# A change to a kernel

A Trainium2 kernel in raw Bass. Each change is traced through the code before it is run; then its result is given, and at the end why.

## The inputs

From the reference program:

~~~python
kernel_name = 'mk_adj_preln_d4_adj_r2_d8c0f4'
~~~

The reference program's inputs, by name, type and shape:

~~~text
x: float32 [4096, 256]
adj: int32 [4096, 4096]
L0_gnn_W: float32 [256, 256]
L0_gnn_a: float32 [512, 1]
L1_gnn_W_self: float32 [256, 256]
L1_gnn_b_self: float32 [256]
L1_gnn_W_nb: float32 [256, 256]
L1_gnn_b_nb: float32 [256]
L1_gnn_W_comb: float32 [512, 256]
L1_gnn_b_comb: float32 [256]
L2_gnn_W_w: float32 [256, 256]
L2_gnn_W_b: float32 [256]
L2_gnn_a: float32 [64, 1]
L3_gnn_W: float32 [256, 256]
L3_gnn_a1: float32 [256]
L3_gnn_a2: float32 [256]
~~~

## The kernel

This version passes the check below. Parts that the changes do not touch are left out, as marked.

~~~python
from contextlib import ExitStack
import numpy as np
import concourse.bass as bass
from concourse import mybir
ALU = mybir.AluOpType
ACT = mybir.ActivationFunctionType
AX = mybir.AxisListType
F32, BF16 = mybir.dt.float32, mybir.dt.bfloat16
I32, I16, U32 = mybir.dt.int32, mybir.dt.int16, mybir.dt.uint32
ds = bass.ds
P = 128
N = 4096
D = 256
T = N // P
JB = N // P
KC = D // P
# ... lines 17 to 23 stand in the diff
    def __init__(self, index, heads, bias):
        self.index, self.heads, self.bias = index, heads, bias
        self.att = heads > 0
        self.own = 0 if heads else D
        self.sums = heads * (D // heads + 1) if heads else D + 1
# ... lines 29 to 35 stand in the diff
        self.nc, self.name, self.all = nc, name, []
        self.apart = self.one("apart")
        self.vln = self.one("vln")
# ... lines 39 to 41 left out
        self.hT = self.one("hT")
        self.o_ps = self.one("o_ps")
        self.o = self.one("o")
# ... lines 45 to 50 stand in the diff
        return self.all[-1]
    def two(self, what):
        return [self.one(f"{what}{p}") for p in range(2)]
# ... lines 54 to 68 left out
        self.base = self.one("base")
# ... lines 70 to 83 left out
class LayerSems(Sems):
    def __init__(self, nc, name):
# ... lines 86 to 89 left out
        self.cs = self.one("cs")
        self.mx = self.one("mx")
        self.abps = self.one("abps")
        self.ab_cp = self.one("ab_cp")
        self.y = self.one("y")
        self.ye = self.one("ye")
        self.own_in = self.two("own_in")
        self.maskf_in = self.one("maskf_in")
        self.masks_in = self.one("masks_in")
        self.acc_done = self.two("acc_done")
        self.acc_free = self.two("acc_free")
        self.idx = self.two("idx")
        self.row_cp = self.two("row_cp")
# ... lines 103 to 108 stand in the diff
        self.e = self.two("e")
        self.pv = self.two("pv")
        self.row_in = self.two("row_in")
        self.by_pool = self.row_in
def build(nc, A, out):
    with ExitStack() as ctx:
        def sb(name, shape, dt=F32):
            return ctx.enter_context(nc.sbuf_tensor(name, shape, dt))
        table = [nc.dram_tensor(f"table{l.index}", [N, l.row], F32, kind="Internal").ap() for l in LAYERS]
        own_d = [A["x"]] + [nc.dram_tensor(f"own{l.index}", [N, D + l.own], F32, kind="Internal").ap()
                            for l in LAYERS[1:]]
        block_d = nc.dram_tensor("block_masks", [(T + 1) * MAXB * P, W], BF16, kind="Internal").ap()
        identf = sb("identf", [P, P])
        identb = sb("identb", [P, 4, P], BF16)
# ... lines 123 to 125 left out
        zrow = sb("zrow", [1, 512], BF16)
        wp = [sb(f"wp{l.index}", [P, KC, l.cols]) for l in LAYERS]
        brow = [sb(f"brow{l.index}", [1, l.cols]) if l.bias else None for l in LAYERS]
        raw = [sb(f"raw{i}", [P, KC, D]) for i in range(4)]
        rawT = [sb(f"rawT{i}", [P, KC, D]) for i in range(2)]
        comb = sb("comb", [P, 2 * KC, D])
        bcol = sb("bcol", [P, 2, KC])
# ... lines 133 to 139 stand in the diff
        nblk = sb("nblk", [1, 4], I32)
        arena = sb("arena", [P, 2, MAXB * 2 * ROW])
        flat = arena[:, :, :].rearrange("p a b -> p (a b)")
        at = [0]
        def carve(words, dt, pattern=None, **k):
            v = flat[:, at[0]:at[0] + words].bitcast(dt)
            at[0] += words
            return v.rearrange(pattern, **k) if pattern else v
        MT = P + 2
        maskN = [carve(N // 2, BF16) for _ in range(2)]
        maskT = [carve(JB * MT // 2, BF16, "p (b m) -> p b m", b=JB) for _ in range(2)]
        onehot = [carve(N // 2, BF16, "p (k b) -> p k b", b=JB) for _ in range(2)]
        slots = carve(N // 2, I16, "p (k b) -> p k b", b=JB)
        assert at[0] <= 2 * MAXB * 2 * ROW
        flag = sb("flag", [P, JB], BF16)
        cum = sb("cum", [P, JB])
        rank = sb("rank", [P, JB])
        rank16 = sb("rank16", [P, 2, JB], I16)
# ... lines 158 to 164 stand in the diff
        rowsc = [sb(f"rowsc{k}", [P, T * 8]) for k in range(2)]
        rows = [sb(f"rows_{c}", [P, ROW]) for c in range(2)]
        idx = [sb(f"idx_{c}", [P, 1], I32) for c in range(2)]
# ... lines 168 to 174 stand in the diff
        prob = [sb(f"prob_{c}", [P, 8, P]) for c in range(2)]
# ... lines 176 to 181 stand in the diff
        mhalf = sb("mhalf", [P, 1])
        rstd = sb("rstd", [P, 1])
        hc = sb("hc", [P, D])
# ... lines 185 to 188 left out
        bank = [ctx.enter_context(nc.psum_tensor(f"bank{i}", [P, 512], F32)) for i in range(8)]
        z = [bank[0:2], bank[2:4]]
        acc = bank[4:6]
        tpb, opb = bank[6], bank[7]
# ... lines 193 to 216 stand in the diff
            eng.sem_inc(S.apart, 1)
        def blocks_of(eng, t):
# ... lines 219 to 231 stand in the diff
                pool.wait_ge(S.vln, t * 3 + 3 + 1)
                nc.gpsimd.tensor_tensor(rstd[:, :], veps[:, :], mhalf[:, :], ALU.pow).then_inc(S.rstd, 1)
            return step
        def add_up(pool, S, l):
            def step(t, p, i):
                pool.wait_ge(S.o, t + 2)
                pool.wait_ge(S.hs, t + 2)
                nc.gpsimd.tensor_tensor(hsum[:, 0:l.sums], hsum[:, 0:l.sums], tab[p][:, 0:l.sums], ALU.add)\
                  .then_inc(S.hs, 1)
            return step
        def turn(pe, S):
            def step(t, p, i):
                pe.wait_ge(S.hc, t + 2)
                pe.wait_ge(S.hT, t + 1)
                for k in range(KC):
                    last = nc.tensor.transpose(tpb[:, k * P:(k + 1) * P], hc[:, k * P:(k + 1) * P], identf[:, :])
                last.then_inc(S.hT_ps, 1)
            return step
        def turn_out(act, S):
            def step(t, p, i):
                act.wait_ge(S.hT_ps, t + 2)
                act.wait_ge(S.o_ps, t + 1)
                nc.scalar.activation(hT[:, :, :].rearrange("p k i -> p (k i)"), tpb[:, 0:D], ACT.Relu)\
                  .then_inc(S.hT, 1)
            return step
        def project(pe, S, l):
            def step(t, p, i):
                pe.wait_ge(S.hT, t + 2)
                pe.wait_ge(S.o, t + 1)
                o = opb[:, 0:l.cols]
                for k in range(KC):
                    last = nc.tensor.matmul(o, hT[:, k, :], wp[l.index][:, k, :], start=(k == 0),
                                            stop=(k == KC - 1 and not l.bias))
                if l.bias:
                    last = nc.tensor.matmul(o, onesf[0:1, :], brow[l.index][:, :], start=False, stop=True)
                last.then_inc(S.o_ps, 1)
            return step
        def project_out(act, S, l):
            def step(t, p, i):
                H = l.heads
                act.wait_ge(S.o_ps, t + 2)
                act.wait_ge(S.st_tab[p], i * 16 + 1)
                if l.att:
                    F = D // H
                    dst = tab[p][:, 0:l.sums].rearrange("p (h f) -> p h f", h=H)[:, :, 0:F]
                    nc.scalar.copy(dst, opb[:, 0:D].rearrange("p (h f) -> p h f", h=H))
# ... lines 278 to 286 stand in the diff
                nc.vector.bn_stats(stats[:, :], xo[p][:, 0:D]).then_inc(S.vln, 1)
                dve.wait_ge(S.vln, t * 3 + 2)
                apart(dve, S)
                nc.vector.bn_aggr(mv[:, :], stats[:, :]).then_inc(S.vln, 1)
                dve.wait_ge(S.vln, t * 3 + 2 + 1)
                nc.vector.tensor_scalar(veps[:, :], mv[:, 1:2], EPS, None, ALU.add).then_inc(S.vln, 1)
            return step
        def center(dve, S):
            def step(t, p, i):
                dve.wait_ge(S.rstd, t + 2)
                dve.wait_ge(S.hT_ps, t + 1)
                nc.vector.tensor_scalar(hc[:, :], xo[p][:, 0:D], mv[:, 0:1], rstd[:, 0:1], ALU.subtract, ALU.mult)\
                  .then_inc(S.hc, 1)
            return step
        def listing(blk, S):
            @blk.sync
            def _(sp):
                def w_in(dst, src):
                    sp.dma_start(dst, src).then_inc(S.w_in, 16)
# ... lines 306 to 320 left out
                def x_tile(t, p, i):
                    sp.wait_ge(S.x_used[p], i + 1)
                    sp.dma_start(xo[p][:, 0:D], rows_of(A["x"], t)).then_inc(S.x_in[p], 16)
                def masks_out(t, p, i):
                    sp.wait_ge(S.base, t + 2)
                    first, count = blocks_of(sp, t)
                    with sp.Fori(0, count) as b:
                        g = first + b
                        for c in range(2):
                            sp.wait_ge(S.blk[c], g + 2)
# ... lines 331 to 337 stand in the diff
                for p in range(2):
                    sp.wait_ge(S.st_tab[p], 16 * T // 2 + 1)
            @blk.gpsimd
            def _(pool):
                nc.gpsimd.memset(identf[:, :], 0.0).then_inc(S.const, 1)
                nc.gpsimd.memset(upper[:, :], 1.0).then_inc(S.const, 1)
                nc.gpsimd.iota(slots, [[1, P], [0, JB]], base=0, channel_multiplier=0).then_inc(S.ident, 1)
                nc.gpsimd.iota(place32[:, :, 0], [[1, JB]], base=0, channel_multiplier=0).then_inc(S.ident, 1)
                nc.gpsimd.iota(place32[:, :, 1], [[0, JB]], base=0, channel_multiplier=1).then_inc(S.ident, 1)
                pool.wait_ge(S.const, 2 + 1)
                nc.gpsimd.affine_select(out=identf[:, :], in_=identf[:, :], compare_op=ALU.not_equal, fill=1.0,
                                        base=0, pattern=[[-1, P]], channel_multiplier=1).then_inc(S.ident, 1)
                nc.gpsimd.affine_select(out=upper[:, :], in_=upper[:, :], compare_op=ALU.is_ge, fill=0.0,
                                        base=0, pattern=[[1, P]], channel_multiplier=-1).then_inc(S.ident, 1)
                nc.gpsimd.memset(hsum[:, :], 0.0).then_inc(S.hs, 1)
                def adjacency(t, p, i):
                    pool.wait_ge(S.cnt[p], i + 1)
                    pool.dma_start(maskN[p], rows_of(A["adj"], t)).then_inc(S.mask_in[p], 16)
                tiles(pool, (adjacency, 2), (root(pool, S), -1), (add_up(pool, S, LAYERS[0]), -2))
                pool.wait_ge(S.base, T + 1)
            @blk.tensor
            def _(pe):
# ... lines 360 to 398 left out
                def ranks_of(t, p, i):
                    pe.wait_ge(S.flag, t + 2)
                    pe.wait_ge(S.base, t + 1)
# ... lines 402 to 404 left out
                def pick(t, p, i):
                    pe.wait_ge(S.base, t + 2)
                    first, count = blocks_of(pe, t)
# ... lines 408 to 422 left out
            def _(act):
                act.wait_ge(S.wset, 1 + 1)
                def keep_masks(t, p, i):
                    for q in range(4):
                        act.wait_ge(S.mt, t * 4 + q + 2)
                        nc.scalar.copy(maskT[p][:, 8 * q:8 * q + 8, 0:P], tb16[q % 2]).then_inc(S.mtc, 1)
                def block_masks(t, p, i):
                    act.wait_ge(S.base, t + 2)
                    first, count = blocks_of(act, t)
# ... lines 432 to 441 left out
            def _(dve):
                V = [0]
                def link(ins):
                    V[0] += 1
                    ins.then_inc(S.v, 1)
# ... lines 447 to 456 left out
                nc.vector.memset(none[0][:, :], 0.0).then_inc(S.ini, 1)
# ... lines 458 to 461 left out
                for i, dst in enumerate((rawT[0][:, :, :], rawT[1][:, :, :], wp[2][:, :, 0:D], wp[3][:, :, 0:D])):
                    dve.wait_ge(S.wt, i + 2)
                    ins = nc.vector.tensor_copy(dst, bank[i][:, :].rearrange("p (k n) -> p k n", k=KC))
                    if i < 2:
                        ins.then_inc(S.wtc, 1)
# ... lines 467 to 475 left out
                for l in (LAYERS[0], LAYERS[2], LAYERS[3]):
                    H, F = l.heads, D // l.heads
# ... lines 478 to 491 left out
                def ranking(t, p, i):
                    dve.wait_ge(S.pre, t + 2)
                    k = [0]
                    def step(ins):
                        k[0] += 1
                        ins.then_inc(S.rankv, 1)
                        dve.wait_ge(S.rankv, t * R + k[0] + 1)
# ... lines 499 to 510 left out
                    for c in range(2):
                        ins = nc.vector.tensor_scalar(rank16[:, c, :], rank[:, :], -2.0 * N - c * P, None, ALU.add)
                    ins.then_inc(S.base, 1)
                def columns(t, p, i):
                    dve.wait_ge(S.base, t + 2)
                    apart(dve, S)
                    first, count = blocks_of(dve, t)
                    with dve.Fori(0, count) as b:
# ... lines 519 to 529 left out
                        for c in range(2):
# ... lines 531 to 535 left out
                            nc.vector.tensor_tensor(index[:, ds(g * 2 + c, 1)], rank[:, c:c + 1],
                                                    picked[c][:, P + 1:P + 2], ALU.add).then_inc(S.indexed[c], 1)
# ... lines 538 to 540 left out
                def x_center(t, p, i):
                    center(dve, S)(t, p, i)
                    dve.wait_ge(S.hc, t + 2)
                    dve.sem_inc(S.x_used[p], 1)
                tiles(dve, (flags, 1), (x_stats, -1), (columns, 0), (ranking, 1), (x_center, -1))
# ... lines 546 to 570 stand in the diff
                    sp.dma_start(own[p][:, 0:D + l.own], rows_of(own_d[l.index], t)).then_inc(S.own_in[p], 16)
# ... lines 572 to 585 stand in the diff
                if nxt and nxt.att:
                    if l.att:
                        pool.wait_ge(S.cs_ps, 1 + 1)
                    nc.gpsimd.memset(hsum[:, :], 0.0).then_inc(S.hs, 1)
                def gather(c):
                    nc.gpsimd.indirect_dma_start(
                        rows[c][:, 0:l.row], None, table[l.index][:, :],
                        bass.IndirectOffsetOnAxis(idx[c][:, :].bitcast(U32), 0)).then_inc(S.row_in[c], 16)
                for c in range(2):
                    nc.gpsimd.tensor_copy(idx[c][:, :], index[:, c:c + 1]).then_inc(S.idx[c], 1)
# ... lines 596 to 603 stand in the diff
                            pool.wait_ge(S.row_cp[c], g + 2)
                            nc.gpsimd.tensor_copy(idx[c][:, :], index[:, ds(g * 2 + 2 + c, 1)]).then_inc(S.idx[c], 1)
                        for c in range(2):
                            pool.wait_ge(S.idx[c], g + 3)
                            if l.att:
# ... lines 609 to 618 stand in the diff
                        g = first + b
                        for c in range(2):
                            pool.wait_ge(S.t[c], g + 2)
                            sc = score[c][:, 0:l.heads, :]
# ... lines 623 to 634 stand in the diff
                    pool.wait_ge(S.row_in[c], total * 16 + 16)
                    apart(pool, S)
            @blk.tensor
            def _(pe):
                H = l.heads
# ... lines 640 to 648 stand in the diff
                    hb = min(H, 4)
                    with pe.Fori(0, count) as b:
                        g = first + b
                        for c in range(2):
                            pe.wait_ge(S.row_in[c], g * 16 + 16)
                            pe.wait_ge(S.zx[c], g + 1)
                            m = maskf[:, ds(b, 1), c * P:(c + 1) * P].rearrange("q a w -> q (a w)")
                            for h in range(0, H, 4):
                                o = z[c][h // 4]
                                nc.tensor.matmul(o[:, 0:hb * P], m,
                                                 identb[:, 0:hb, :].rearrange("p a b -> p (a b)"),
                                                 start=True, stop=False)
                                for k in range(hb):
                                    s = l.sums + h + k
                                    last_mm = nc.tensor.matmul(
# ... lines 664 to 675 stand in the diff
                            pe.wait_ge(S.e[c], g + 2)
                            pe.wait_ge(S.row_cp[c], g + 2)
                            for h in range(max(H, 1)):
                                r = arena[:, p, ds(b * (2 * ROW) + (c * ROW + h * F), F)]
                                wt = prob[c][:, h, :] if l.att else mask32[c][:, :]
# ... lines 681 to 687 stand in the diff
                                         stop=True).then_inc(S.acc_done[p], 1)
                def row_terms(t, p, i):
                    pe.wait_ge(S.ab[p], i + 2)
                    for v in range(2):
                        for h in range(H):
                            mm = nc.tensor.matmul(z[v][h // 4][:, (h % 4) * P:(h % 4 + 1) * P],
                                                  ab[p][:, v, h:h + 1].to_broadcast([P, P]), identf[:, :],
# ... lines 695 to 728 stand in the diff
                            nc.scalar.activation(prob[c][:, 0:H, :], score[c][:, 0:H, :], ACT.Exp)\
                              .then_inc(S.e[c], 1)
                def elu(t, p, i):
                    act.wait_ge(S.y, t + 2)
                    nc.scalar.activation(yneg[:, :], yneg[:, :], ACT.Exp).then_inc(S.ye, 1)
                def row_terms(t, p, i):
                    act.wait_ge(S.abps, t + 2)
                    for v in range(2):
                        for h in range(0, H, 4):
                            n = min(4, H)
# ... lines 739 to 753 stand in the diff
                H = l.heads
                for p in range(2):
                    ins = nc.vector.memset(tab[p][:, :], 1.0)
# ... lines 757 to 766 stand in the diff
                        ins.then_inc(S.mx, 1)
                        dve.wait_ge(S.mx, t * MX + k[0] + 1)
                    step(nc.vector.memset(scmax[p][:, 0:H, :], -BIG))
                    apart(dve, S)
                    with dve.Fori(0, count) as b:
                        g = first + b
                        for c in range(2):
                            dve.wait_ge(S.z[c], g + 2)
                            for h in range(0, H, 4):
                                n = min(4, H)
                                ins = nc.vector.tensor_reduce(
                                    scmax[p][:, h:h + n, ds(b * 2 + c, 1)],
                                    z[c][h // 4][:, 0:n * P].rearrange("p (h i) -> p h i", h=n), AX.X, ALU.max)
                            ins.then_inc(S.zx[c], 1)
                    for c in range(2):
                        dve.wait_ge(S.zx[c], first + count + 1)
                    zm, s, m = small[:, 0, 0:H], small[:, 1, 0:H], small[:, 2, 0:H]
                    step(nc.vector.tensor_reduce(zm, scmax[p][:, 0:H, :], AX.X, ALU.max))
                    dve.wait_ge(S.abps, t + 1)
# ... lines 786 to 800 stand in the diff
                        with dve.Fori(0, count) as b:
                            g = first + b
                            for c in range(2):
                                dve.wait_ge(S.row_cp[c], g + 2)
# ... lines 805 to 814 stand in the diff
                                                                         low[c][:, h, :], ALU.add, ALU.max)
                                ins.then_inc(S.t[c], 1)
                    else:
                        dve.wait_ge(S.masks_in, (first + count) * 16 + 1)
                        apart(dve, S)
                        with dve.Fori(0, count) as b:
                            g = first + b
                            for c in range(2):
                                dve.wait_ge(S.pv[c], g + 1)
                                m = masks[:, ds(b, 1), c * P:(c + 1) * P].rearrange("q a w -> q (a w)")
                                nc.vector.tensor_scalar(mask32[c][:, :], m, -1.0, None, ALU.is_gt).then_inc(S.e[c], 1)
                YD = (2, 2, 2, 1)[l.index]
                def link(ins, t, k):
                    ins.then_inc(S.yd, 1)
                    dve.wait_ge(S.yd, t * YD + k + 1)
                def divide(t, p, i):
                    dve.wait_ge(S.acc_done[p], i + 2)
                    if l.att:
                        F = D // H
# ... lines 834 to 836 left out
                        ins = nc.vector.tensor_tensor(yh, a[:, :, 0:F], den[:, 0:H].unsqueeze(2).to_broadcast([P, H, F]),
                                                      ALU.mult)
                        ins.then_inc(S.acc_free[p], 1)
# ... lines 840 to 842 left out
                    else:
                        link(nc.vector.tensor_scalar(den[:, 0:1], acc[p][:, D:D + 1], 1.0, None, ALU.max), t, 1)
                        link(nc.vector.reciprocal(den[:, 1:2], den[:, 0:1]), t, 2)
                        dve.wait_ge(S.own_in[p], 16 * (i + 1) + 1)
                        nc.vector.scalar_tensor_tensor(y[:, :], acc[p][:, 0:D], den[:, 1:2], own[p][:, D:2 * D],
                                                       ALU.mult, ALU.add).then_inc(S.acc_free[p], 1)
                def result(t, p, i):
                    x = own[p][:, 0:D]
                    xn = xo[p][:, 0:D]
                    dve.wait_ge(S.own_in[p], 16 * (i + 1) + 1)
                    dve.wait_ge(S.st_own[p], i * 16 + 1)
                    dve.wait_ge(S.acc_free[p], i + 2)
                    if l.index == 3:
                        nc.vector.tensor_tensor(xn, y[:, :], x, ALU.add).then_inc(S.xo[p], 1)
                    elif l.index == 1:
                        nc.vector.scalar_tensor_tensor(xn, y[:, :], 0.0, x, ALU.max, ALU.add)\
                          .then_inc(S.xo[p], 1)
                    else:
                        dve.wait_ge(S.ye, t + 2)
                        link(nc.vector.scalar_tensor_tensor(y[:, :], y[:, :], 0.0, yneg[:, :], ALU.max, ALU.add), t, 2)
                        nc.vector.scalar_tensor_tensor(xn, y[:, :], -1.0, x, ALU.add, ALU.add)\
                          .then_inc(S.xo[p], 1)
# ... lines 865 to 877 stand in the diff
                if s not in S.by_pool:
                    nc.gpsimd.sem_inc(s, 1)
# ... lines 880 to 885 left out
        for l in LAYERS:
            nxt = LAYERS[l.index + 1] if l.index < 3 else None
            phase(f"layer{l.index}_", lambda blk, S, l=l, nxt=nxt: layer(blk, l, nxt, S), LayerSems)
# ... lines 889 to 905 left out
~~~

## The check

Each version is built for the chip and then run in the instruction-level simulator with its race detector on. The run must end, and the outputs must be finite and agree with the reference within bounds. A version can fail by a data race, a semaphore race, a deadlock, NaN or inf, wrong values, a read of memory that it has not written, or a refusal by the build. The simulator fills memory that was never written with NaN and refuses most reads of bytes that still belong to an earlier tile. The race detector takes semaphore waits and drains, with what follows from them, as order. Queue order serves between TensorE's matmuls and transposes, except in the row-tile case below; on another engine it does not order a compute instruction's write after an earlier compute instruction's read, whatever the distance. It also counts as data races, when nothing orders them, two engines on one PSUM bank and 32-partition quadrant, reads included; two matmuls from different row tiles of one tiling mode into one bank and quadrant; and two Pool instructions in which different Q7 cores both read or both write the same 16 partitions, the cores being counted from each operand's start partition. A wait on an engine's compute instruction covers its earlier compute instructions. Most reads of SBUF or PSUM bytes last written under another tensor's name are refused, padding included.

## Change 1, to the kernel above

~~~diff
--- before.py
+++ after.py
@@ -17,7 +17,6 @@
 W = 2 * P
 MAXB = N // W
 BIG = 1e30
-FLOOR = -1e20
 SLOPE = 0.2
 EPS = 1e-5
 class Layer:
@@ -29,7 +28,8 @@
         self.row = self.sums + heads
         self.cols = 2 * D if not heads else D + 2 * heads
 LAYERS = [Layer(0, 1, False), Layer(1, 0, True), Layer(2, 8, True), Layer(3, 1, False)]
-ROW = max(l.row for l in LAYERS)
+BLOCKS = "blocks"
+ROW = max(l.row + l.heads for l in LAYERS)
 OWN = D + max(l.own for l in LAYERS)
 class Sems:
     def __init__(self, nc, name):
@@ -45,6 +45,7 @@
         self.hs = self.one("hs")
         self.st_tab = self.two("st_tab")
         self.st_own = self.two("st_own")
+        self.st_self = self.two("st_self")
         self.xo = self.two("xo")
     def one(self, what):
         self.all.append(self.nc.alloc_semaphore(name=self.name + what))
@@ -103,6 +104,7 @@
         self.z = self.two("z")
         self.zx = self.two("zx")
         self.ab = self.two("ab")
+        self.none = self.two("none")
         self.low = self.two("low")
         self.t = self.two("t")
         self.nm = self.two("nm")
@@ -133,7 +135,7 @@
         bcomb = sb("bcomb", [1, D])
         avec = [sb("avec0", [P, 2, D]), None, sb("avec2", [P, 2, 32]), sb("avec3", [P, 2, D])]
         prod = sb("prod", [P, D])
-        index = sb("index", [P, 2 * (T + 1) * MAXB], I32)
+        index = sb("index", [P, 2 * (T + 1) * MAXB + 4], I32)
         base = sb("base", [1, T + 2], I32)
         blocks = sb("blocks", [1, T], I32)
         nblkf = sb("nblkf", [1, 1])
@@ -158,7 +160,8 @@
         place32 = sb("place32", [P, JB, 2], I32)
         block = [sb(f"block{c}", [P, P], BF16) for c in range(2)]
         own = [sb(f"own_{p}", [P, OWN]) for p in range(2)]
-        xo = [sb(f"xo_{p}", [P, OWN]) for p in range(2)]
+        xo = [sb(f"xo_{p}", [P, D]) for p in range(2)]
+        selfp = [sb(f"selfp_{p}", [P, D]) for p in range(2)]
         tab = [sb(f"tab_{p}", [P, ROW]) for p in range(2)]
         maskf = sb("maskf", [P, MAXB, W], BF16)
         masks = sb("masks", [P, MAXB, W], BF16)
@@ -168,7 +171,7 @@
         scmax = [sb(f"scmax_{p}", [P, 8, 2 * MAXB]) for p in range(2)]
         small = sb("small", [P, 6, 8])
         ab = [sb(f"ab_{p}", [P, 2, 8]) for p in range(2)]
-        none = [sb(f"none_{p}", [P, P]) for p in range(2)]
+        none = [sb(f"none_{p}", [P, P], BF16) for p in range(2)]
         abB = [sb(f"abB_{p}", [P, 2, 8, P]) for p in range(2)]
         low = [sb(f"low_{c}", [P, 8, P]) for c in range(2)]
         score = [sb(f"score_{c}", [P, 8, P]) for c in range(2)]
@@ -176,6 +179,7 @@
         mask32 = [sb(f"mask32_{c}", [P, P]) for c in range(2)]
         hsum = sb("hsum", [P, ROW])
         csum = sb("csum", [P, ROW])
+        csb = sb("csb", [P, 3, ROW], BF16)
         stats = sb("stats", [P, 6])
         mv = sb("mv", [P, 2])
         veps = sb("veps", [P, 1])
@@ -193,24 +197,37 @@
         tb16 = [bank[i][:, :].bitcast(BF16).rearrange("p (b i) -> p b i", b=8) for i in range(2)]
         counts, ranks, picked = bank[4], bank[5], bank[2:4]
         def tiles(eng, *steps):
-            leads = [lead for _, lead in steps]
-            def run(t):
-                for step, lead in steps:
-                    if 0 <= t + lead < T:
-                        step(t + lead, (t + lead) % 2, (t + lead) // 2)
+            leads = [step[1] for step in steps]
+            marked = [step[1] for step in steps if BLOCKS in step]
+            def run(tile):
+                bases = {}
+                for lead in range(min(marked), max(marked) + 2) if marked else ():
+                    if tile(lead) or tile(lead - 1):
+                        at_ = tile(lead)[0] if tile(lead) else T
+                        bases[lead] = load(eng, base, at_, 0, T * MAXB)
+                for step in steps:
+                    where = tile(step[1])
+                    if where and BLOCKS in step:
+                        first = bases[step[1]]
+                        count = nc.s_assert_within(
+                            eng.snap(bases[step[1] + 1] - first), 1, MAXB,
+                            skip_runtime_bounds_check_because="4096 columns fill at most MAXB blocks")
+                        step[0](*where, first, count)
+                    elif where:
+                        step[0](*where)
+            def fixed(t):
+                return lambda lead: (t + lead, (t + lead) % 2, (t + lead) // 2) if 0 <= t + lead < T else None
             lo = -min(leads + [0])
             lo += lo % 2
             hi = T - max(leads + [0])
             hi -= hi % 2
             for t in range(-max(leads), lo):
-                run(t)
+                run(fixed(t))
             with eng.Fori(0, (hi - lo) // 2) as j:
                 for q in range(2):
-                    for step, lead in steps:
-                        c = lo + q + lead
-                        step(j * 2 + c, c % 2, j + c // 2)
+                    run(lambda lead: (j * 2 + (lo + q + lead), (lo + q + lead) % 2, j + (lo + q + lead) // 2))
             for t in range(hi, T - min(leads)):
-                run(t)
+                run(fixed(t))
         def load(eng, tensor, at_, lo, hi):
             return eng.value_load(tensor[0:1, ds(at_, 1)], min_val=lo, max_val=hi)
         def apart(eng, S):
@@ -219,13 +236,15 @@
             return load(eng, base, t, 0, T * MAXB - 1), load(eng, blocks, t, 1, MAXB)
         def rows_of(ap, t):
             return ap[ds(t * P, P), :]
-        def stores(sp, S, l):
+        def ap_cols(ap, t, lo, hi):
+            return ap[ds(t * P, P), lo:hi]
+        def table_out(sp, S, l):
             def step(t, p, i):
                 sp.wait_ge(S.o, t + 2)
                 apart(sp, S)
                 sp.dma_start(rows_of(table[l.index], t), tab[p][:, 0:l.row]).then_inc(S.st_tab[p], 16)
-                if l.index:
-                    sp.dma_start(rows_of(own_d[l.index], t), xo[p][:, 0:D + l.own]).then_inc(S.st_own[p], 16)
+                if not l.att:
+                    sp.dma_start(ap_cols(own_d[l.index], t, D, 2 * D), selfp[p][:, :]).then_inc(S.st_self[p], 16)
             return step
         def root(pool, S):
             def step(t, p, i):
@@ -278,9 +297,9 @@
                     nc.scalar.copy(tab[p][:, l.sums:l.row], opb[:, D:D + H])
                     nc.scalar.copy(rowsc[l.index % 2][:, ds(t * H, H)], opb[:, D + H:D + 2 * H]).then_inc(S.o, 1)
                 else:
-                    act.wait_ge(S.st_own[p], i * 16 + 1)
+                    act.wait_ge(S.st_self[p], i * 16 + 1)
                     nc.scalar.copy(tab[p][:, 0:D], opb[:, 0:D])
-                    nc.scalar.copy(xo[p][:, D:2 * D], opb[:, D:2 * D]).then_inc(S.o, 1)
+                    nc.scalar.copy(selfp[p][:, :], opb[:, D:2 * D]).then_inc(S.o, 1)
             return step
         def stats_of(dve, S):
             def step(t, p, i):
@@ -331,7 +350,7 @@
                         for c in range(2):
                             sp.dma_start(block_d[ds(g * P, P), c * P:(c + 1) * P], block[c][:, :])\
                               .then_inc(S.blk_out, 16)
-                tiles(sp, (x_tile, 0), (stores(sp, S, LAYERS[0]), -2), (masks_out, 0))
+                tiles(sp, (x_tile, 0), (table_out(sp, S, LAYERS[0]), -2), (masks_out, 0))
                 total = load(sp, base, T, 1, T * MAXB)
                 sp.wait_ge(S.blk_out, total * 32 + 1)
                 apart(sp, S)
@@ -546,25 +565,21 @@
         def layer(blk, l, nxt, S):
             @blk.sync
             def _(sp):
-                def masks_in(t, into, sem):
-                    first, count = blocks_of(sp, t)
+                def masks_in(first, count, into, sem):
                     with sp.Fori(0, count) as b:
                         g = first + b
                         sp.dma_start(into[:, ds(b, 1), :].rearrange("q a w -> q (a w)"),
                                      block_d[ds(g * P, P), :]).then_inc(sem, 16)
-                def for_maxima(t, p, i):
-                    if l.att:
-                        before = load(sp, base, t, 0, T * MAXB)
-                        for c in range(2):
-                            sp.wait_ge(S.z[c], before + 1)
-                            apart(sp, S)
-                        masks_in(t, maskf, S.maskf_in)
-                def for_scores(t, p, i):
-                    before = load(sp, base, t, 0, T * MAXB)
+                def for_maxima(t, p, i, first, count):
                     for c in range(2):
-                        sp.wait_ge(S.nm[c] if l.att else S.e[c], before + 1)
+                        sp.wait_ge(S.z[c], first + 1)
                         apart(sp, S)
-                    masks_in(t, masks, S.masks_in)
+                    masks_in(first, count, maskf, S.maskf_in)
+                def for_scores(t, p, i, first, count):
+                    for c in range(2):
+                        sp.wait_ge(S.nm[c] if l.att else S.e[c], first + 1)
+                        apart(sp, S)
+                    masks_in(first, count, masks, S.masks_in)
                 def own_in(t, p, i):
                     sp.wait_ge(S.xo[p], i + 1)
                     apart(sp, S)
@@ -572,14 +587,17 @@
                 def result_out(t, p, i):
                     sp.wait_ge(S.xo[p], i + 2)
                     apart(sp, S)
-                    sp.dma_start(rows_of(out, t), xo[p][:, 0:D]).then_inc(S.st_own[p], 16)
-                if nxt:
-                    tiles(sp, (for_maxima, 2), (stores(sp, S, nxt), -2), (own_in, 1), (for_scores, 1))
-                else:
-                    tiles(sp, (for_maxima, 2), (own_in, 1), (result_out, -1), (for_scores, 1))
+                    sp.dma_start(ap_cols(own_d[nxt.index], t, 0, D) if nxt else rows_of(out, t), xo[p][:, :])\
+                      .then_inc(S.st_own[p], 16)
+                steps = [(table_out(sp, S, nxt), -3)] if nxt else []
+                if l.att:
+                    steps.append((for_maxima, 2, BLOCKS))
+                tiles(sp, *steps, (for_scores, 1, BLOCKS), (result_out, -1), (own_in, 1))
                 for p in range(2):
                     if nxt:
                         sp.wait_ge(S.st_tab[p], 16 * T // 2 + 1)
+                    if nxt and not nxt.att:
+                        sp.wait_ge(S.st_self[p], 16 * T // 2 + 1)
                     sp.wait_ge(S.st_own[p], 16 * T // 2 + 1)
             @blk.gpsimd
             def _(pool):
@@ -596,8 +614,7 @@
                 for c in range(2):
                     pool.wait_ge(S.idx[c], 1 + 1)
                     gather(c)
-                def next_rows(t, p, i):
-                    first, count = blocks_of(pool, t)
+                def next_rows(t, p, i, first, count):
                     with pool.Fori(0, count) as b:
                         g = first + b
                         for c in range(2):
@@ -609,10 +626,7 @@
                                 pool.wait_ge(S.z[c], g + 2)
                             apart(pool, S)
                             gather(c)
-                def mask_add(t, p, i):
-                    if not l.att:
-                        return
-                    first, count = blocks_of(pool, t)
+                def mask_add(t, p, i, first, count):
                     pool.wait_ge(S.masks_in, (first + count) * 16 + 1)
                     apart(pool, S)
                     with pool.Fori(0, count) as b:
@@ -623,12 +637,12 @@
                             m = masks[:, ds(b, 1), c * P:(c + 1) * P]
                             nc.gpsimd.tensor_tensor(sc, sc, m.to_broadcast([P, l.heads, P]), ALU.add)\
                               .then_inc(S.nm[c], 1)
-                steps = [(next_rows, 1)]
-                if nxt:
-                    steps.append((root(pool, S), -1))
-                steps.append((mask_add, 0))
+                steps = [(root(pool, S), -2)] if nxt else []
+                steps.append((next_rows, 1, BLOCKS))
                 if nxt and nxt.att:
-                    steps.append((add_up(pool, S, nxt), -2))
+                    steps.append((add_up(pool, S, nxt), -3))
+                if l.att:
+                    steps.append((mask_add, 0, BLOCKS))
                 tiles(pool, *steps)
                 total = load(pool, base, T, 1, T * MAXB)
                 for c in range(2):
@@ -640,9 +654,8 @@
                 if l.att:
                     nc.tensor.matmul(opb[:, 0:l.sums], onesf[:, :], hsum[:, 0:l.sums], start=True, stop=True)\
                       .then_inc(S.cs_ps, 1)
-                    pe.wait_ge(S.cs, 1 + 1)
-                def spread(t, p, i):
-                    first, count = blocks_of(pe, t)
+                    pe.wait_ge(S.cs, 6 + 1)
+                def spread(t, p, i, first, count):
                     pe.wait_ge(S.maskf_in, (first + count) * 16 + 1)
                     pe.wait_ge(S.ab_cp, t + 1)
                     apart(pe, S)
@@ -664,12 +677,16 @@
                                         o[:, k * P:(k + 1) * P], rows[c][:, s:s + 1].to_broadcast([P, P]),
                                         identf[:, :], start=False, stop=(k == hb - 1))
                             last_mm.then_inc(S.z[c], 1)
-                def weigh(t, p, i):
-                    first, count = blocks_of(pe, t)
+                def weigh(t, p, i, first, count):
                     a = acc[p]
                     F = D // H + 1 if H else l.row
                     pe.wait_ge(S.acc_free[p], i + 1)
-                    nc.tensor.matmul(a[:, 0:l.sums], zrow[:, 0:P], zrow[:, 0:l.sums], start=True, stop=False)
+                    if l.att:
+                        pe.wait_ge(S.none[p], i + 2)
+                        nc.tensor.matmul(a[:, 0:l.sums], none[p][:, :], csb[:, 0, 0:l.sums], start=True, stop=False)
+                        nc.tensor.matmul(a[:, 0:l.sums], none[p][:, :], csb[:, 1, 0:l.sums], start=False, stop=False)
+                    else:
+                        nc.tensor.matmul(a[:, 0:l.sums], zrow[:, 0:P], zrow[:, 0:l.sums], start=True, stop=False)
                     with pe.Fori(0, count) as b:
                         g = first + b
                         for c in range(2):
@@ -681,7 +698,7 @@
                                 mm = nc.tensor.matmul(a[:, h * F:(h + 1) * F], wt, r, start=False, stop=False)
                             mm.then_inc(S.pv[c], 1)
                     if l.att:
-                        nc.tensor.matmul(a[:, 0:l.sums], none[p][:, :], csum[:, 0:l.sums], start=False,
+                        nc.tensor.matmul(a[:, 0:l.sums], none[p][:, :], csb[:, 2, 0:l.sums], start=False,
                                          stop=True).then_inc(S.acc_done[p], 1)
                     else:
                         nc.tensor.matmul(a[:, 0:l.sums], zrow[:, 0:P], zrow[:, 0:l.sums], start=False,
@@ -695,34 +712,41 @@
                                                   start=(h % 4 == 0), stop=(h % 4 == 3 or h == H - 1),
                                                   skip_group_check=True)
                     mm.then_inc(S.abps, 1)
-                steps = [(spread, 1)] if l.att else []
+                steps = [(spread, 1, BLOCKS)] if l.att else []
+                if nxt:
+                    steps.append((turn(pe, S), -2))
+                if l.att:
+                    steps.append((row_terms, 1))
                 if nxt:
                     steps.append((project(pe, S, nxt), -2))
-                if l.att:
-                    steps.append((row_terms, 1))
-                steps.append((weigh, 0))
-                if nxt:
-                    steps.append((turn(pe, S), -1))
-                tiles(pe, *steps)
+                tiles(pe, *steps, (weigh, 0, BLOCKS))
             @blk.scalar
             def _(act):
                 H = l.heads
                 if nxt:
                     act.wait_ge(S.tabs, 1 + 1)
-                def keep(t, p, i):
-                    first, count = blocks_of(act, t)
+                def keep(t, p, i, first, count):
                     act.wait_ge(S.acc_done[p], i + 1)
                     apart(act, S)
                     with act.Fori(0, count) as b:
                         g = first + b
                         for c in range(2):
                             act.wait_ge(S.row_in[c], g * 16 + 16)
+                            if H > 1:
+                                nc.scalar.mul(arena[:, p, ds(b * (2 * ROW) + (c * ROW + l.row), H)],
+                                              rows[c][:, l.sums:l.row], SLOPE)
                             nc.scalar.copy(arena[:, p, ds(b * (2 * ROW) + c * ROW, l.row)],
                                            rows[c][:, 0:l.row]).then_inc(S.row_cp[c], 1)
-                def weights(t, p, i):
-                    first, count = blocks_of(act, t)
+                def weights(t, p, i, first, count):
                     with act.Fori(0, count) as b:
                         g = first + b
+                        for c in range(2 if H > 1 else 0):
+                            act.wait_ge(S.t[c], g + 1)
+                            for h in range(H):
+                                f2 = arena[:, p, ds(b * (2 * ROW) + (c * ROW + l.row + h), 1)]
+                                ins = nc.scalar.activation(low[c][:, h, :], abB[p][:, 1, h, :], ACT.Identity,
+                                                           bias=f2, scale=SLOPE)
+                            ins.then_inc(S.low[c], 1)
                         for c in range(2):
                             act.wait_ge(S.nm[c], g + 2)
                             act.wait_ge(S.pv[c], g + 1)
@@ -739,15 +763,15 @@
                             mm = nc.scalar.copy(abB[p][:, v, h:h + n, :].rearrange("p h i -> p (h i)"),
                                                 z[v][h // 4][:, 0:n * P])
                     mm.then_inc(S.ab_cp, 1)
-                steps = [(keep, 1)]
+                steps = [(keep, 1, BLOCKS)]
+                if l.index in (0, 2):
+                    steps.append((elu, -1))
+                if nxt:
+                    steps.append((turn_out(act, S), -2))
+                if l.att:
+                    steps += [(weights, 0, BLOCKS), (row_terms, 1)]
                 if nxt:
                     steps.append((project_out(act, S, nxt), -2))
-                if l.index in (0, 2):
-                    steps.append((elu, -1))
-                if l.att:
-                    steps += [(row_terms, 1), (weights, 0)]
-                if nxt:
-                    steps.append((turn_out(act, S), -1))
                 tiles(act, *steps)
             @blk.vector
             def _(dve):
@@ -757,10 +781,16 @@
                 ins.then_inc(S.tabs, 1)
                 if l.att:
                     dve.wait_ge(S.cs_ps, 1 + 1)
-                    nc.vector.tensor_copy(csum[:, 0:l.sums], opb[:, 0:l.sums]).then_inc(S.cs, 1)
-                MX = 7
-                def maxima(t, p, i):
-                    first, count = blocks_of(dve, t)
+                    c = csum[:, 0:l.sums]
+                    nc.vector.tensor_copy(c, opb[:, 0:l.sums]).then_inc(S.cs, 1)
+                    for k in range(3):
+                        dve.wait_ge(S.cs, 2 * k + 1 + 1)
+                        nc.vector.tensor_copy(csb[:, k, 0:l.sums], c).then_inc(S.cs, 1)
+                        if k < 2:
+                            dve.wait_ge(S.cs, 2 * k + 2 + 1)
+                            nc.vector.tensor_tensor(c, c, csb[:, k, 0:l.sums], ALU.subtract).then_inc(S.cs, 1)
+                MX = 5
+                def maxima(t, p, i, first, count):
                     k = [0]
                     def step(ins):
                         k[0] += 1
@@ -786,15 +816,14 @@
                     f1 = rowsc[l.index % 2][:, ds(t * H, H)]
                     step(nc.vector.tensor_tensor(s, f1, zm, ALU.add))
                     step(nc.vector.scalar_tensor_tensor(m, s, SLOPE, s, ALU.mult, ALU.max))
-                    step(nc.vector.tensor_scalar(s, m, FLOOR, None, ALU.max))
-                    nc.vector.tensor_tensor(ab[p][:, 0, 0:H], f1, s, ALU.subtract)
-                    step(nc.vector.scalar_tensor_tensor(ab[p][:, 1, 0:H], s, -1.0 / SLOPE, f1, ALU.mult, ALU.add))
+                    nc.vector.tensor_tensor(ab[p][:, 0, 0:H], f1, m, ALU.subtract)
+                    nc.vector.scalar_tensor_tensor(ab[p][:, 1, 0:H], m, -1.0 / SLOPE, f1, ALU.mult, ALU.add)\
+                      .then_inc(S.ab[p], 1)
                     step(nc.vector.tensor_scalar(small[:, 3, 0:1], zm[:, 0:1], -0.1 * BIG, None, ALU.is_lt))
                     assert k[0] == MX
-                    nc.vector.tensor_scalar(none[p][:, :], identf[:, :], small[:, 3, 0:1], None, ALU.mult)\
-                      .then_inc(S.ab[p], 1)
-                def scores(t, p, i):
-                    first, count = blocks_of(dve, t)
+                    nc.vector.tensor_scalar(none[p][:, :], identb[:, 0, :], small[:, 3, 0:1], None, ALU.mult)\
+                      .then_inc(S.none[p], 1)
+                def scores(t, p, i, first, count):
                     if l.att:
                         dve.wait_ge(S.ab_cp, t + 2)
                         apart(dve, S)
@@ -805,10 +834,9 @@
                                 dve.wait_ge(S.e[c], g + 1)
                                 f2 = [arena[:, p, ds(b * (2 * ROW) + (c * ROW + l.sums + h), 1)]
                                       for h in range(H)]
-                                for h in range(H):
-                                    ins = nc.vector.tensor_scalar(low[c][:, h, :], abB[p][:, 1, h, :], f2[h], SLOPE,
-                                                                  ALU.add, ALU.mult)
-                                ins.then_inc(S.low[c], 1)
+                                if H == 1:
+                                    nc.vector.tensor_scalar(low[c][:, 0, :], abB[p][:, 1, 0, :], f2[0], SLOPE,
+                                                            ALU.add, ALU.mult).then_inc(S.low[c], 1)
                                 dve.wait_ge(S.low[c], g + 2)
                                 for h in range(H):
                                     ins = nc.vector.scalar_tensor_tensor(score[c][:, h, :], abB[p][:, 0, h, :], f2[h],
@@ -865,13 +893,11 @@
                     if nxt:
                         dve.wait_ge(S.xo[p], i + 2)
                         stats_of(dve, S)(t, p, i)
-                steps = [(divide, -1)]
+                steps = [(center(dve, S), -2)] if nxt else []
+                steps.append((divide, -1))
                 if l.att:
-                    steps.append((maxima, 1))
-                steps += [(result, -1), (scores, 0)]
-                if nxt:
-                    steps.append((center(dve, S), -1))
-                tiles(dve, *steps)
+                    steps.append((maxima, 1, BLOCKS))
+                tiles(dve, *steps, (scores, 0, BLOCKS), (result, -1))
         def phase(name, program, Sems):
             S = Sems(nc, name)
             for s in S.all:
~~~

### Trace

1. The hunks in order:
 - `FLOOR` goes and `ROW` becomes 280.
 - Semaphores `st_self` and `none` are new.
 - `index` gains 4 words, `xo` narrows to D, `selfp` and `csb` are new, and `none` becomes BF16.
 - `tiles` loads `base[t]` and takes each count as a difference. `index[...]` and `block_d` bounds follow from it.
 - `stores` splits into `table_out` and `result_out`, and `project_out` writes `selfp`.
 - SP, Pool, PE, ACT and DVE step lists get new leads and order.
 - `weigh` adds three BF16 matmuls with `none` and `csb`. DVE forms `csb` in a chain on `S.cs`.
 - `maxima` has MX = 5.
 - For H > 1, `low` moves to ACT, reading `arena` at `l.row` and `abB`.

2. Space and bounds. Arena grows 2*32*8*4 = 2048 bytes and `csb` adds 1680. `selfp` adds 2048 and `xo` drops 2048, `none` drops 512, and the row tiles add about 200. The net is about 3.4 KB. The printed buffers come to about 200,300 of about 212,800 bytes, with a few small ones left out. With first at most 512 and b at most 15, g is at most 527. `index` is then read at 1057 < 1060, and `block_d` has exactly 528 blocks. `arena` at c*280 + 272 + 8 ends at the slot end.

3. `tiles`. At t + L = 31 on a trip outside the `Fori`, `tile(L+1)` is None, so base is loaded at T = 32, the total. The entry is loaded because `tile(lead - 1)` is valid. At t + L = 0 both 0 and 1 are loaded. With min lead -3, lo = 4 and c >= 1. Unmarked lists load nothing. Nothing is skipped. The lines that write `base` and `blocks` are left out.

4. Do the `cs` counts agree? They start at 1 and the copy gives 2. For k=0: wait 2, copy 3, wait 3, subtract 4. For k=1: wait 4, copy 5, wait 5, subtract 6. For k=2: wait 6, copy 7. PE waits for 7. Three BF16 pieces hold about 24 bits. MX counts memset, zm, s, m and small3, which is 5.

5. Does a row without neighbours survive without FLOOR? zm = -1e30, m = -2e29, ab0 = 2e29 and ab1 = 1e30. The score is 2e29, and the mask brings it to -8e29, so exp gives 0. The product `none` * `csb` supplies the mean. All is finite. `none[p]` is rewritten in `maxima(t+1)` after `divide(t-1)` waited on `acc_done`, so PE has finished with it. PE waits `S.none[p], i + 2`, matching one increment per tile.

6. Is there a deadlock in the new order? At trip t, DVE `center(t-2)` needs Pool `root(t-2)`, the first step there, which needs stats from trip t-1. PE `spread(t+1)` needs DVE `maxima(t+1)`, which follows `divide(t-1)`, fed by `weigh(t-1)`. ACT `turn_out(t-2)` needs PE `turn(t-2)`, which comes after `spread`. `weights(t)` interleaves with `scores(t)`, `mask_add(t)` and `weigh(t)`, and PE reaches the last after `project(t-2)`, fed by `turn_out`. SP `for_scores(t+1)` waits for `mask_add(t)`. No cycle shows.

7. Reuse of the stores' buffers. `result(t)` rewrites `xo[p]` after `st_own` and after its `acc_free` wait, which covers the earlier `center(t-2)`. `selfp` is guarded by `S.st_self[p], i * 16 + 1`. For `tab`, `project_out(t-1)` at trip t+1 follows `turn_out`, hence `root(t-1)`, hence Pool's `add_up(t-3)`. The columns D:2D and 0:D of `own_d` are disjoint, and both semaphores are awaited at 257. Each of these is ordered.

8. ACT now writes and reads its own `arena` words. `keep(t)` writes them at trip t-1, and `weights(t)` reads them as `bias=f2`. On ordinary trips `keep(t+1)` waits on `row_in` for a gather that Pool issued after `row_cp` of tile t's last block. On tile 31 with two or more blocks, block 0 is covered through `row_in`, `z`, `ab`, `abps` and ACT's own `abps` wait. Later blocks are covered by the preceding `nm` wait, since `mask_add(31)` follows `next_rows(31)`. A tile 31 of one block would lack cover, and the input's density is not printed.

9. ACT also reads `abB[p][:, 1, h, :]`, which ACT itself wrote in `row_terms(t)` at trip t-1. Formerly only DVE read it, behind `dve.wait_ge(S.ab_cp, t + 2)`. In `weights` the only wait before the new activation is `act.wait_ge(S.t[c], g + 1)`. At b = 0 that reaches only the scores of tile t-1. Does anything else bring `ab_cp` of tile t back to ACT?
 - Middle trip, t = 10: `turn_out(8)` waits on PE `turn(8)`, queued after `spread(11)`, whose wait `S.ab_cp, 12` covers `row_terms(10)`. Ordered.
 - First, t = 0: `keep(1)` waits on `row_in` of tile 1's second block. Its gather waited on `z` from `spread(1)`, which waited on `ab_cp` 2. Ordered when tile 1 has two blocks.
 - Last, t = 31: there is no `spread(32)` and no `keep(32)`.

10. Tile 31 followed to the end, layer 2. At trip 30 ACT runs `row_terms(31)` (copies into `abB[1]`, `ab_cp` becomes 33), then `project_out(28)`. Its waits are `o_ps` from PE `project(28)`, which needed `hT(28)` and `o(27)`, both earlier on ACT, and an old `st_tab`.
 At trip 31 `elu(30)` waits `y` from `divide(30)`, which needs `weigh(30)` and so only `weights(30)`. `turn_out(29)` waits `hT_ps(29)`, from `hc(29)`, `rstd(29)` and `stats(29)` at DVE trip 30, and from `hT(28)`. None of these follows the copies. `weights(31)` then waits `t[c]` for tile 30, and the `low` activation reads `abB[1]`. DVE's wait on `ab_cp` 33 is in `scores(31)`, whose first `t` increment comes after this `low`. The read is therefore not ordered after the write by any semaphore.

11. Does ACT's queue order it? The PSUM page of the Trainium skill calls ScalarE's queue strict FIFO, which concerns issue. The VectorE page of the Trainium skill says a same-engine read-after-write needs a semaphore, with a stale ScalarE result measured as a following operand. It also says an intervening op removed staleness on VectorE, so values here are likely right. The check, however, takes waits and drains as order.

12. Weighing: arithmetic, counts and slots hold, and no cycle appears. The unordered ACT write and read of `abB[1]` on tile 31 of layer 2 exists whatever the input. The forecast is a report of a data race, with some doubt whether distant same-engine read-after-write is counted.

Verdict before the run: it fails with a data race (chance of passing: 42 in 100).

### Result

The version failed with a data race.

~~~text
RaceCondition: Single-core race (core 0)
READ(abB_1) without proper synchronization with prior op WRITE(abB_1) which is Activation instruction #2148, but this READ is only synchronized with Activation instructions through #2145.
Prior Instruction I-14214 : ACT TensorCopy out=[dt.float32@abB_1_set+1024:[[2048, 128], [1, 512]]] in=[dt.float32@bank2_set:[[512, 128], [1, 512]]] 
Current Instruction I-14262 : ACT Activation out=[dt.float32@low_0_set:[[1024, 128], [1, 128]]] in=[dt.float32@abB_1_set+1024:[[2048, 128], [1, 128]], dt.float32@arena_set:R[Activation_tmp_14260][[17920, 128], [1, 1]], 0.2, 0] func=ActivationFunctionType.Identity 
~~~

## Why change 1 failed

Another version passed the same check. Against the failing version (the hunks that bear on the fault; 11 others are left out):

~~~diff
--- before.py
+++ after.py
@@ -737,10 +737,14 @@
                                               rows[c][:, l.sums:l.row], SLOPE)
                             nc.scalar.copy(arena[:, p, ds(b * (2 * ROW) + c * ROW, l.row)],
                                            rows[c][:, 0:l.row]).then_inc(S.row_cp[c], 1)
-                def weights(t, p, i, first, count):
+                def weights(t, p, i, first, count, end):
+                    if H > 1:
+                        act.wait_ge(S.ab_cp, t + 2)
+                        apart(act, S)
                     with act.Fori(0, count) as b:
                         g = first + b
                         for c in range(2 if H > 1 else 0):
+                            act.wait_ge(S.row_cp[c], g + 2)
                             act.wait_ge(S.t[c], g + 1)
                             for h in range(H):
                                 f2 = arena[:, p, ds(b * (2 * ROW) + (c * ROW + l.row + h), 1)]
~~~

In layer 2 (H = 8), change 1 moves the `low` computation from DVE to ACT: `nc.scalar.activation(low[c][:, h, :], abB[p][:, 1, h, :], ACT.Identity, bias=f2, scale=SLOPE)`. `row_terms` on ACT wrote that buffer one trip earlier. In the kernel before the change the reader was DVE, behind `dve.wait_ge(S.ab_cp, t + 2)`. The ACT read has only `act.wait_ge(S.t[c], g + 1)`, which at the first block reaches the previous tile's scores.

The message fits. The write from `bank2` to `abB_1+1024` is v = 1, h = 0, the third of four copies, #2148. Synchronization ends at #2145, just before the first copy. That is likely the last exp of `weights` for the previous tile, brought back through `e`, `weigh`, `divide`, `y` and `elu`. The tile is not named. It is likely 31, since no `spread(32)` exists to return `ab_cp`.

The repair's `act.wait_ge(S.ab_cp, t + 2)` waits for the last copy's completion, 33 on tile 31. It cures the race.

The deciding rule comes from the message: an ACT read needs synchronization with an earlier ACT write. The VectorE page likewise reports that AWS's compiler wants a semaphore for a same-engine read-after-write. Whether a chip would be harmed is unsettled. Other ACT instructions intervene, and the page measured one intervening op as enough on DVE only (this kernel on a chip: not run).

The trace in hindsight. The forecast was right. Step 9 found the missing `ab_cp` return and step 10 followed it to tile 31. Its account that only `weights(30)` comes back agrees with the stop at #2145.

Step 8 is false in "A tile 31 of one block would lack cover". Pool runs `next_rows(31)`, with `pool.wait_ge(S.row_cp[c], g + 2)`, before `mask_add(30)`. ACT waits for that step's `nm` in `weights(30)`, so the arena words are covered even with one block. The passing version's added `row_cp` wait makes this order explicit.

The result settles step 12's doubt: same-engine distance does not excuse the read. Step 2's total of about 200,300 bytes rested partly on left-out buffers.

To carry over. When a computation moves to the engine that wrote its input, check that the wait the old reader had on that write moves with it, and test the last tile, where a later tile's steps no longer bring the order back.
